# A change to a kernel

A Trainium2 kernel in raw Bass. Each change is traced through the code before it is run; then its result is given, and at the end why.

## The inputs

The reference program's inputs, by name, type and shape:

~~~text
L0_attn_x: float32 [4, 2048, 256]
L0_attn_qkv_w: float32 [256, 768]
L0_attn_qkv_b: float32 [768]
L0_attn_out_w: float32 [256, 256]
L0_attn_out_b: float32 [256]
L0_ffn_gate_w: float32 [16, 256]
L0_ffn_gate_bias: float32 [16]
L0_ffn_w1: float32 [16, 192, 256]
L0_ffn_w2: float32 [16, 256, 192]
L0_ffn_w3: float32 [16, 192, 256]
L0_ffn_ws1: float32 [192, 256]
L0_ffn_ws2: float32 [256, 192]
L0_ffn_ws3: float32 [192, 256]
L0_c: float32 [4, 256]
L0_wmod: float32 [256, 1536]
~~~

## The kernel

This version passes the check below. Parts that the changes do not touch are left out, as marked.

~~~python
from contextlib import ExitStack
import numpy as np
import concourse.bass as bass
from concourse import mybir
F32 = mybir.dt.float32
I32 = mybir.dt.int32
U32 = mybir.dt.uint32
BF16 = mybir.dt.bfloat16
ALU = mybir.AluOpType
ACT = mybir.ActivationFunctionType
AX = mybir.AxisListType
B, T, D, H, HD = 4, 2048, 256, 16, 16
N = B * T
NT = N // 128
E, I, G = 16, 192, 4
NE = E + 1
TOPK = 4
PARTS = 2
FIRST = (0, 32)
TILES = (32, 32)
MT = max(TILES)
NI = tuple(n * TOPK + E - 1 for n in TILES)
BIG = 1e30
EPS = 1e-5
class Queues:
    ENGINES = ("sync", "tensor", "vector", "scalar", "gpsimd")
    def __init__(self, nc, ctx):
        self.nc, self.ctx = nc, ctx
        self.q = {e: [] for e in self.ENGINES}
        self.sem, self.count = {}, {}
    def add(self, engine, fn, after=(), mark=None, dma=False):
        if mark is not None:
            if mark not in self.sem:
                self.sem[mark] = self.ctx.enter_context(self.nc.semaphore(mark))
                self.count[mark] = 0
            self.count[mark] += 16 if dma else 1
        flat = [x for t in after if t is not None for x in ([t] if isinstance(t[0], str) else t)]
        self.q[engine].append((fn, tuple(flat), mark, 16 if dma else 1))
        return None if mark is None else (mark, self.count[mark])
    def everything(self):
        return list(self.count.items())
    def pause(self, engine, tokens):
        self.q[engine].append((None, tuple(tokens), None, 0))
    def play(self, engine, eng):
        seen = {}
        for fn, after, mark, inc in self.q[engine]:
# ... lines 47 to 55 left out
class Arena:
    def __init__(self, nc, start):
        self.nc, self.at, self.n = nc, start, 0
    def __call__(self, name, shape, dt):
        size = int(np.prod(shape[1:])) * (2 if dt == BF16 else 4)
        size = (size + 31) // 32 * 32
        t = self.nc.alloc_sbuf_tensor_at(name, shape, dt, offset=self.at)
        self.at += size
        return t
def program(nc, x, wqk, wv, bqk, bv, wo, ob, gw, gbias, w13, w2, cT, wmod, ropec, ropes, consts, fconst, out):
    def scratch(name, shape, dt=F32):
        return nc.dram_tensor(name, shape, dt, kind="Internal").ap()
    parts_d = scratch("qk_parts", [B, H, 2, 3, HD, T], BF16)
    v_d = scratch("v_rows", [B, 4, 128, T // 128, 68])
# ... lines 70 to 72 left out
    mod_d = scratch("mod_rows", [4, B, D])
# ... lines 74 to 76 left out
    with ExitStack() as ctx:
        Q = Queues(nc, ctx)
        PB = ctx.enter_context(nc.psum_tensor("PB", [128, 8, 512], F32))
        A = Arena(nc, (int(nc.sbuf_base) + 31) // 32 * 32)
        ident = A("ident", [128, 128], F32)
        identb = A("identb", [128, 128], BF16)
        m1 = A("m1", [128, 128], BF16)
        mhalf = A("mhalf", [128, 4], F32)
        mT = A("mT", [128, 4, 4], F32)
        obB = A("obB", [128, 256], F32)
        wo_s = A("wo_s", [128, 4, 256], F32)
        phase_start = A.at
        wm_s = A("wm_s", [128, 2, 1536], F32)
        cT_s = A("cT_s", [128, 2, 4], F32)
        ce = A("ce", [128, 2, 4], F32)
        cd = A("cd", [128, 2, 4], F32)
        cr = A("cr", [128, 2, 4], F32)
        sc = A("sc", [128, 2, 4], F32)
        scb = A("scb", [128, 2, 4, 128], F32)
        cons = A("cons", [128, 2, 128], F32)
        graw = A("graw", [1, 4, 4, 256], F32)
        gneg = A("gneg", [1, 4, 256], F32)
        gsg = A("gsg", [1, 4, 256], F32)
        wqk_s = A("wqk_s", [128, 2, 512], F32)
        wv_s = A("wv_s", [128, 2, 256], F32)
        bqk_s = A("bqk_s", [128, 4], F32)
        bvB = A("bvB", [128, 256], F32)
        rC = A("rC", [128, T], F32)
        rS = A("rS", [128, T], F32)
        xt = A("xt", [128, 2, 4, 256], F32)
        st6 = A("st6", [128, 2, 4, 6], F32)
        mv = A("mv", [128, 2, 4, 2], F32)
        ve = A("ve", [128, 2, 4], F32)
        rstd = A("rstd", [128, 2, 4], F32)
        xn = A("xn", [128, 2, 4, 256], F32)
        hT = A("hT", [128, 2, 2, 512], F32)
        ta = A("ta", [128, 2, 512], F32)
        tb = A("tb", [128, 2, 512], F32)
        r = A("r", [128, 2, 4, 512], F32)
        pe_ = A("pe_", [128, 2, 4, 512], F32)
        pt = A("pt", [128, 2, 3, 4, 512], BF16)
        vst = A("vst", [128, 2, 4, 4, 68], F32)
        def load(dst, src, mark, after=()):
            return Q.add("sync", lambda e: e.dma_start(dst, src), after=after, mark=mark, dma=True)
        load(cT_s[:, :, :], cT, "l_mod")
        load(cons[:, :, :], consts, "l_mod")
        t_mod = load(wm_s[:, :, :], wmod.rearrange("(k p) n -> p k n", p=128), "l_mod")
        xch = x.rearrange("(c t p) d -> c p t d", t=4, p=128)
        x_free = [None, None]
        tx = {}
        def load_x(c):
            tx[c] = load(xt[:, c % 2], xch[c], f"l_x{c % 2}", [x_free[c % 2]])
        load_x(0)
        load_x(1)
        load(wqk_s[:, :, :], wqk.rearrange("(k p) n -> p k n", p=128), "l_w")
        load(wv_s[:, :, :], wv.rearrange("(k p) n -> p k n", p=128), "l_w")
        load(bqk_s[:, :], bqk, "l_w")
        load(bvB[:, :], bv.partition_broadcast(128), "l_w")
        load(obB[:, :], ob.partition_broadcast(128), "l_w")
        load(wo_s[:, :, :], wo, "l_w")
        load(rC[:, :], ropec, "l_w")
        t_w = load(rS[:, :], ropes, "l_w")
        t = Q.add("scalar", lambda e: e.activation(ce[:, :, :], cT_s[:, :, :], ACT.Exp, scale=-1.0),
                  after=[t_mod], mark="c_exp")
        t = Q.add("vector", lambda e: e.tensor_scalar(cd[:, :, :], ce[:, :, :], 1.0, None, ALU.add), after=[t, t_mod], mark="c_v")
        t = Q.add("vector", lambda e: e.reciprocal(cr[:, :, :], cd[:, :, :]), after=[t], mark="c_v")
        t = t_sc = Q.add("vector", lambda e: e.tensor_tensor(sc[:, :, :], cT_s[:, :, :], cr[:, :, :], ALU.mult), after=[t], mark="c_v")
        Q.add("vector", lambda e: e.tensor_copy(ident[:, :], cons[:, 0, :]), mark="c_k")
        Q.add("vector", lambda e: e.tensor_copy(identb[:, :], cons[:, 0, :]), mark="c_k")
        Q.add("vector", lambda e: e.tensor_copy(m1[:, :], cons[:, 1, :]), mark="c_k")
        t_k = Q.add("vector", lambda e: e.memset(mhalf[:, :], -0.5), mark="c_k")
        Q.add("vector", lambda e: e.memset(vst[:, :, :, :, :], 1.0), mark="c_k")
        t_vst = ("c_k", Q.count["c_k"])
        for n, (kind, f) in enumerate([(k, f) for k in (0, 1) for f in (0, 1)]):
            for k in (0, 1):
                col = kind * 256 + f * 128
                t = Q.add("tensor", lambda e, n=n, k=k, col=col: e.matmul(
                    PB[:, 7, 4 * n:4 * n + 4], wm_s[:, k, col:col + 128], sc[:, k, :], start=k == 0, stop=k == 1),
                    after=[t_mod, t_sc], mark="m_mod")
        t = Q.add("vector", lambda e: e.tensor_copy(mT[:, :, :], PB[:, 7, 0:16].rearrange("p (n b) -> p n b", b=4)),
                  after=[t], mark="c_m")
        t_mT = Q.add("vector", lambda e: e.tensor_scalar(mT[:, 2:4, :], mT[:, 2:4, :], 1.0, None, ALU.add), after=[t], mark="c_m")
        t_gate = t_mT
        for n, kind in enumerate((2, 5, 3, 4)):
            for b in range(4):
                for k in (0, 1):
                    t = Q.add("tensor", lambda e, k=k, b=b, kind=kind, n=n: e.matmul(
                        PB[0:1, 3 + b // 2 + 2 * (n % 2), 256 * (b % 2):256 * (b % 2) + 256], sc[:, k, b:b + 1],
                        wm_s[:, k, kind * 256:kind * 256 + 256], start=k == 0, stop=k == 1), after=[t_gate], mark="m_gate")
            src = PB[0:1, 3 + 2 * (n % 2):5 + 2 * (n % 2), :].rearrange("p a (b d) -> p (a b) d", d=256)
            dst = graw[:, n]
            if n == 3:
                t = Q.add("vector", lambda e, dst=dst, src=src: e.tensor_scalar(dst, src, 1.0, None, ALU.add), after=[t], mark="c_g")
            else:
                t = Q.add("vector", lambda e, dst=dst, src=src: e.tensor_copy(dst, src), after=[t], mark="c_g")
            if n < 2:
                t = Q.add("vector", lambda e, dst=dst: e.tensor_scalar(gneg[:, :, :], dst, -1.0, None, ALU.mult), after=[t], mark="c_g")
                t = Q.add("vector", lambda e, dst=dst: e.tensor_scalar(gsg[:, :, :], dst, 0.0, 2.0, ALU.is_ge, ALU.mult), after=[t], mark="c_g")
                t = Q.add("vector", lambda e, dst=dst: e.tensor_tensor(gneg[:, :, :], dst, gneg[:, :, :], ALU.max), after=[t], mark="c_g")
                t = Q.add("vector", lambda e: e.tensor_scalar(gneg[:, :, :], gneg[:, :, :], 0.25, None, ALU.max), after=[t], mark="c_g")
                t = Q.add("vector", lambda e, dst=dst: e.scalar_tensor_tensor(
                    out=dst, in0=gsg[:, :, :], scalar=-1.0, in1=gneg[:, :, :], op0=ALU.add, op1=ALU.mult), after=[t], mark="c_g")
            t_gate = t
        t_modd = Q.add("sync", lambda e: e.dma_start(mod_d.rearrange("(o n) b d -> o n b d", o=1), graw[:, :, :, :]),
                       after=[t], mark="w_mod", dma=True)
        tp_free = [None, None]
        qk_free = [None] * 4
        v_free = [None] * 2
        hT_free = [None, None]
        r_free = [None, None]
        pe_free = [None, None]
        pt_free = [None, None]
        vst_free = [None, None]
        xn_free = [None, None]
        ro = [None, None]
        now = {}
        def p_norm(c):
            s = c % 2
            for i in range(4):
                t = Q.add("vector", lambda e, i=i: e.bn_stats(st6[:, s, i, :], xt[:, s, i, :]), after=[tx[c]], mark="ln")
            for i in range(4):
                t = Q.add("vector", lambda e, i=i: e.bn_aggr(mv[:, s, i, :], st6[:, s, i, :]), after=[t], mark="ln")
            t = Q.add("vector", lambda e: e.tensor_scalar(ve[:, s, :], mv[:, s, :, 1], EPS, None, ALU.add), after=[t], mark="ln")
            now["rs", c] = Q.add("gpsimd", lambda e: e.tensor_tensor(rstd[:, s, :], ve[:, s, :], mhalf[:, :], ALU.pow),
                                 after=[t, t_k], mark="rs")
        def p_rows(c):
            s, b = c % 2, c // 4
            for i in range(4):
                t = Q.add("vector", lambda e, i=i: e.tensor_scalar(
                    xn[:, s, i, :], xt[:, s, i, :], mv[:, s, i, 0:1], rstd[:, s, i:i + 1], ALU.subtract, ALU.mult),
                    after=[now["rs", c], xn_free[s]], mark="xn")
            x_free[s] = t
            if c + 2 < 16:
                load_x(c + 2)
            for f in (0, 1):
                for i in range(4):
                    tt = Q.add("tensor", lambda e, i=i, f=f: e.transpose(
                        PB[:, f, 128 * i:128 * i + 128], xn[:, s, i, 128 * f:128 * f + 128], ident[:, :]),
                        after=[t, t_k, tp_free[f]], mark="tp")
                th = Q.add("scalar", lambda e, f=f: e.activation(
                    hT[:, s, f, :], PB[:, f, :], ACT.Identity, bias=mT[:, f, b:b + 1], scale=mT[:, 2 + f, b:b + 1]),
                    after=[tt, t_mT, hT_free[s]], mark="hT")
                tp_free[f] = th
            xn_free[s] = tt
            now["hT", c] = th
        def p_qkv(c):
            s, b, tok = c % 2, c // 4, (c % 4) * 512
            th = now["hT", c]
            for z in (0, 1):
                tq = []
                for m in (2 * z, 2 * z + 1):
                    for f in (0, 1):
                        t = Q.add("tensor", lambda e, m=m, f=f: e.matmul(
                            PB[:, 2 + m, :], wqk_s[:, f, 128 * m:128 * m + 128], hT[:, s, f, :], start=f == 0, stop=f == 1),
                            after=[th, t_w, qk_free[m], t_gate], mark="qk")
                    tq.append(t)
                lo, hi = 2 + 2 * z, 3 + 2 * z
                C, S = rC[:, tok:tok + 512], rS[:, tok:tok + 512]
                def rot(dst, bank, tab):
                    return lambda e: e.scalar_tensor_tensor(out=dst, in0=PB[:, bank, :], scalar=bqk_s[:, bank - 2:bank - 1],
                                                            in1=tab, op0=ALU.add, op1=ALU.mult)
                for half, (tl, th_, op) in enumerate(((C, S, ALU.subtract), (S, C, ALU.add))):
                    Q.add("vector", rot(ta[:, half], lo, tl), after=[tq[0], ro[half]], mark="rot")
                    t = Q.add("vector", rot(tb[:, half], hi, th_), after=[tq[1]], mark="rot")
                    ro[half] = Q.add("gpsimd", lambda e, half=half, z=z, op=op: e.tensor_tensor(
                        r[:, s, 2 * z + half, :], ta[:, half], tb[:, half], op), after=[t, r_free[s]], mark="rsum")
                qk_free[2 * z] = qk_free[2 * z + 1] = t
            for m in range(2):
                for i in (2 * m, 2 * m + 1):
                    for f in (0, 1):
                        t = Q.add("tensor", lambda e, m=m, i=i, f=f: e.matmul(
                            PB[:, 6 + m, 256 * (i % 2):256 * (i % 2) + 256], hT[:, s, f, 128 * i:128 * i + 128],
                            wv_s[:, f, :], start=f == 0, stop=f == 1), after=[th, v_free[m]], mark="v")
                for i in (2 * m, 2 * m + 1):
                    v_free[m] = Q.add("vector", lambda e, m=m, i=i: e.tensor_tensor(
                        vst[:, s, :, i, :].rearrange("p g (h d) -> p g h d", d=17)[:, :, :, 0:16],
                        PB[:, 6 + m, 256 * (i % 2):256 * (i % 2) + 256].rearrange("p (g h d) -> p g h d", g=4, d=16),
                        bvB[:, :].rearrange("p (g h d) -> p g h d", g=4, d=16), ALU.add),
                        after=[t, vst_free[s], t_w, t_vst], mark="vb")
            hT_free[s] = t
            vst_free[s] = Q.add("sync", lambda e: e.dma_start(
                v_d[b].rearrange("g p t e -> p g t e")[:, :, 4 * (c % 4):4 * (c % 4) + 4, :], vst[:, s]),
                after=[v_free[1]], mark=f"w_v{s}", dma=True)
            now["r", c] = ro[1]
        def p_hi(c):
            s = c % 2
            t = Q.add("scalar", lambda e: e.activation(pt[:, s, 0], r[:, s], ACT.Copy), after=[now["r", c], pt_free[s]], mark="p_hi")
            r_free[s] = now["rest", c] = Q.add("gpsimd", lambda e: e.tensor_tensor(pe_[:, s], r[:, s], pt[:, s, 0], ALU.subtract),
                                               after=[t, pe_free[s]], mark="p_rest")
        def p_lo(c):
            s, b, tok = c % 2, c // 4, (c % 4) * 512
            t = Q.add("scalar", lambda e: e.activation(pt[:, s, 1], pe_[:, s], ACT.Copy), after=[now["rest", c]], mark="p_mid")
            t = pe_free[s] = Q.add("vector", lambda e: e.tensor_tensor(pt[:, s, 2], pe_[:, s], pt[:, s, 1], ALU.subtract),
                                   after=[t], mark="p_lo")
            for z in (0, 1):
                for k in range(3):
                    for half in (0, 1):
                        dst = parts_d[b, :, z, k, 8 * half:8 * half + 8, tok:tok + 512]
                        pt_free[s] = Q.add("sync", lambda e, k=k, z=z, half=half, dst=dst: e.dma_start(
                            dst, pt[:, s, k, 2 * z + half, :]), after=[t], mark=f"w_p{s}", dma=True)
        stages = ((p_rows, 1), (p_qkv, 2), (p_lo, 4), (p_hi, 3), (p_norm, 0))
        for it in range(16 + 4):
            for stage, d in stages:
                if 0 <= it - d < 16:
                    stage(it - d)
        done_p = Q.everything()
        A.at = phase_start
        L = A("L", [128, NT, 16], F32)
# ... lines 285 to 289 left out
        FC = MT + NI[0] + 1 + 1 + 2 * E
# ... lines 291 to 295 left out
        mx = A("mx", [128, 4, 16, 4], F32)
        nm = A("nm", [128, 4, 16], F32)
        nh = A("nh", [16, 2, 2, 128], BF16)
        XI = 5
# ... lines 300 to 309 left out
        R = {n: A(n, [128, MT, 16], F32) for n in ("sg", "sb_", "rk", "cm", "sa")}
# ... lines 311 to 318 left out
        ON = A("ON", [128, 4, T], F32)
        qo_at = A.at
        QO = A("QO", [98, 3, 4, T], BF16)
        ko_at = A.at
        KO = A("KO", [98, 3, 4, T], BF16)
        v_at = A.at
        V = A("V", [128, 2, 16, 68], F32)
        NP = 5
        P = A("P", [128, NP, 2, 512], F32)
        for e in Q.ENGINES:
            Q.pause(e, done_p)
        t_mx = Q.add("vector", lambda e: e.memset(mx[:, :, :, :], -3.0e38), mark="a_mx")
        t_ones = Q.add("gpsimd", lambda e: e.memset(KO[96:98, :, :, :], 1.0), mark="a_ones")
        t_o0 = Q.add("vector", lambda e: e.memset(PB[:, 7, :], 0.0), mark="a_o0")
        Q.pause("vector", [t_mx, t_o0])
        def load_g(g, after):
            b, h0, s = g // 4, 4 * (g % 4), (g + 2) % 3
            for dst, z, plan in ((QO, 0, ((0, 0, 3), (48, 0, 2), (80, 0, 1))),
                                 (KO, 1, ((0, 0, 1), (16, 0, 1), (32, 0, 1), (48, 1, 1), (64, 1, 1), (80, 2, 1)))):
                for row, k, n in plan:
                    t = load(dst[row:row + 16 * n, s], parts_d[b, h0:h0 + 4, z, k:k + n].rearrange("h k d t -> (k d) h t"), f"l_g{s}", after)
            return t
        def load_v(g, after):
            return load(V[:, g % 2], v_d[g // 4, g % 4], f"l_v{g % 2}", after)
        units = [0]
        unit_read = []
        unit_banks = [4, 5, 6]
# ... lines 346 to 358 left out
        loaded = {}
# ... lines 360 to 376 left out
                            now["mx"] = Q.add("vector", lambda e: e.tensor_reduce(
                                mx[:, j, t, kc:kc + 1], PB[:, bank, 0:n], AX.X, ALU.max), after=[tk], mark="mx")
# ... lines 379 to 381 left out
                    now["nm"] = Q.add("vector", lambda e: e.tensor_reduce(nm[:, j, :], mx[:, j], AX.X, ALU.max, negate=True),
                                      after=[now["mx"]], mark="nm")
# ... lines 384 to 398 left out
        on_tok = {}
# ... lines 400 to 596 left out
        for g in range(3):
# ... lines 598 to 603 left out
        def load_w13(part):
            lo, hi = part
            for f in (0, 1):
                t_ew["w13"] = load(W13[f][:, lo:hi], w13[f, :, lo:hi], "l_ew", [done_g[14]])
        for emit in max_units(0):
            emit()
# ... lines 610 to 778 left out
        def drain(f):
            for _ in f:
                pass
# ... lines 782 to 800 left out
        A.at = qo_at + NE * 2 * I * 4
        W2 = [A("W20", [128, NE, 256], F32)]
        GB = A("GB", [128, 4, 256], F32)
        assert A.at <= ko_at
        A.at = ko_at + NE * 2 * I * 4
# ... lines 806 to 809 left out
        A.at = v_at
# ... lines 811 to 814 left out
        XS = 6
        xs = A("xs", [128, XS, 256], F32)
        yg = A("yg", [128, 2, 4, 256], F32)
        A.at = on_at
# ... lines 819 to 822 left out
        for lo, hi in ((0, 6), (6, 12), (12, NE)):
# ... lines 824 to 855 left out
        RB = 8
# ... lines 857 to 951 left out
        count = [0]
# ... lines 953 to 993 left out
        def _(eng):
            Q.play("sync", eng)
# ... lines 996 to 1000 left out
        def _(eng):
            Q.play("vector", eng)
        @block.scalar
        def _(eng):
            Q.play("scalar", eng)
        @block.gpsimd
        def _(eng):
            Q.play("gpsimd", eng)
def tables():
# ... lines 1010 to 1014 left out
    cons = np.zeros((128, 2, 128), np.float32)
# ... lines 1016 to 1024 left out
    return np.ascontiguousarray(np.tile(c, (16, 1))), np.ascontiguousarray(np.tile(s, (16, 1))), cons, fcon
def kernel(L0_attn_x, L0_attn_qkv_w, L0_attn_qkv_b, L0_attn_out_w, L0_attn_out_b, L0_ffn_gate_w, L0_ffn_gate_bias,
# ... lines 1027 to 1030 left out
    qkv_w, qkv_b = np.asarray(L0_attn_qkv_w), np.asarray(L0_attn_qkv_b)
    head = np.arange(H)[:, None] * HD
    cols = [(z * D + head + 2 * np.arange(8)[None, :] + o).reshape(-1) for z in (0, 1) for o in (0, 1)]
    wo = np.zeros((4, 4, 32, D), np.float32)
    wo[:, :, 0:HD, :] = np.asarray(L0_attn_out_w).reshape(4, 4, HD, D)
    w1 = np.concatenate([np.asarray(L0_ffn_w1), np.asarray(L0_ffn_ws1)[None]], 0)
# ... lines 1037 to 1039 left out
    ropec, ropes, cons, fcon = tables()
    arrays = {
# ... lines 1042 to 1045 left out
        "bv": a(qkv_b[2 * D:]),
# ... lines 1047 to 1060 left out
    args = {n: nc.dram_tensor(f"in_{n}", v.shape, mybir.dt.from_np(v.dtype), kind="ExternalInput").ap()
            for n, v in arrays.items()}
    args["out"] = nc.dram_tensor("out_0", (N, D), F32, kind="ExternalOutput").ap()
# ... lines 1064 to 1067 left out
~~~

## The check

Each version is built for the chip and then run in the instruction-level simulator with its race detector on. The run must end, and the outputs must be finite and agree with the reference within bounds. A version can fail by a data race, a semaphore race, a deadlock, NaN or inf, wrong values, a read of memory that it has not written, or a refusal by the build. The simulator fills memory that was never written with NaN and refuses most reads of bytes that still belong to an earlier tile.

## Change 1, to the kernel above

~~~diff
--- before.py
+++ after.py
@@ -54,11 +54,11 @@
             if mark is not None:
                 ins.then_inc(self.sem[mark], inc)
 class Arena:
-    def __init__(self, nc, start):
-        self.nc, self.at, self.n = nc, start, 0
+    def __init__(self, nc, at, end=None):
+        self.nc, self.at, self.end = nc, at, end
     def __call__(self, name, shape, dt):
-        size = int(np.prod(shape[1:])) * (2 if dt == BF16 else 4)
-        size = (size + 31) // 32 * 32
+        size = (int(np.prod(shape[1:])) * (2 if dt == BF16 else 4) + 31) // 32 * 32
+        assert self.end is None or self.at + size <= self.end, name
         t = self.nc.alloc_sbuf_tensor_at(name, shape, dt, offset=self.at)
         self.at += size
         return t
@@ -85,202 +85,10 @@
         mT = A("mT", [128, 4, 4], F32)
         obB = A("obB", [128, 256], F32)
         wo_s = A("wo_s", [128, 4, 256], F32)
-        phase_start = A.at
-        wm_s = A("wm_s", [128, 2, 1536], F32)
-        cT_s = A("cT_s", [128, 2, 4], F32)
-        ce = A("ce", [128, 2, 4], F32)
-        cd = A("cd", [128, 2, 4], F32)
-        cr = A("cr", [128, 2, 4], F32)
-        sc = A("sc", [128, 2, 4], F32)
-        scb = A("scb", [128, 2, 4, 128], F32)
-        cons = A("cons", [128, 2, 128], F32)
-        graw = A("graw", [1, 4, 4, 256], F32)
-        gneg = A("gneg", [1, 4, 256], F32)
-        gsg = A("gsg", [1, 4, 256], F32)
-        wqk_s = A("wqk_s", [128, 2, 512], F32)
-        wv_s = A("wv_s", [128, 2, 256], F32)
-        bqk_s = A("bqk_s", [128, 4], F32)
-        bvB = A("bvB", [128, 256], F32)
-        rC = A("rC", [128, T], F32)
-        rS = A("rS", [128, T], F32)
-        xt = A("xt", [128, 2, 4, 256], F32)
-        st6 = A("st6", [128, 2, 4, 6], F32)
-        mv = A("mv", [128, 2, 4, 2], F32)
-        ve = A("ve", [128, 2, 4], F32)
-        rstd = A("rstd", [128, 2, 4], F32)
-        xn = A("xn", [128, 2, 4, 256], F32)
-        hT = A("hT", [128, 2, 2, 512], F32)
-        ta = A("ta", [128, 2, 512], F32)
-        tb = A("tb", [128, 2, 512], F32)
-        r = A("r", [128, 2, 4, 512], F32)
-        pe_ = A("pe_", [128, 2, 4, 512], F32)
-        pt = A("pt", [128, 2, 3, 4, 512], BF16)
-        vst = A("vst", [128, 2, 4, 4, 68], F32)
-        def load(dst, src, mark, after=()):
-            return Q.add("sync", lambda e: e.dma_start(dst, src), after=after, mark=mark, dma=True)
-        load(cT_s[:, :, :], cT, "l_mod")
-        load(cons[:, :, :], consts, "l_mod")
-        t_mod = load(wm_s[:, :, :], wmod.rearrange("(k p) n -> p k n", p=128), "l_mod")
-        xch = x.rearrange("(c t p) d -> c p t d", t=4, p=128)
-        x_free = [None, None]
-        tx = {}
-        def load_x(c):
-            tx[c] = load(xt[:, c % 2], xch[c], f"l_x{c % 2}", [x_free[c % 2]])
-        load_x(0)
-        load_x(1)
-        load(wqk_s[:, :, :], wqk.rearrange("(k p) n -> p k n", p=128), "l_w")
-        load(wv_s[:, :, :], wv.rearrange("(k p) n -> p k n", p=128), "l_w")
-        load(bqk_s[:, :], bqk, "l_w")
-        load(bvB[:, :], bv.partition_broadcast(128), "l_w")
-        load(obB[:, :], ob.partition_broadcast(128), "l_w")
-        load(wo_s[:, :, :], wo, "l_w")
-        load(rC[:, :], ropec, "l_w")
-        t_w = load(rS[:, :], ropes, "l_w")
-        t = Q.add("scalar", lambda e: e.activation(ce[:, :, :], cT_s[:, :, :], ACT.Exp, scale=-1.0),
-                  after=[t_mod], mark="c_exp")
-        t = Q.add("vector", lambda e: e.tensor_scalar(cd[:, :, :], ce[:, :, :], 1.0, None, ALU.add), after=[t, t_mod], mark="c_v")
-        t = Q.add("vector", lambda e: e.reciprocal(cr[:, :, :], cd[:, :, :]), after=[t], mark="c_v")
-        t = t_sc = Q.add("vector", lambda e: e.tensor_tensor(sc[:, :, :], cT_s[:, :, :], cr[:, :, :], ALU.mult), after=[t], mark="c_v")
-        Q.add("vector", lambda e: e.tensor_copy(ident[:, :], cons[:, 0, :]), mark="c_k")
-        Q.add("vector", lambda e: e.tensor_copy(identb[:, :], cons[:, 0, :]), mark="c_k")
-        Q.add("vector", lambda e: e.tensor_copy(m1[:, :], cons[:, 1, :]), mark="c_k")
-        t_k = Q.add("vector", lambda e: e.memset(mhalf[:, :], -0.5), mark="c_k")
-        Q.add("vector", lambda e: e.memset(vst[:, :, :, :, :], 1.0), mark="c_k")
-        t_vst = ("c_k", Q.count["c_k"])
-        for n, (kind, f) in enumerate([(k, f) for k in (0, 1) for f in (0, 1)]):
-            for k in (0, 1):
-                col = kind * 256 + f * 128
-                t = Q.add("tensor", lambda e, n=n, k=k, col=col: e.matmul(
-                    PB[:, 7, 4 * n:4 * n + 4], wm_s[:, k, col:col + 128], sc[:, k, :], start=k == 0, stop=k == 1),
-                    after=[t_mod, t_sc], mark="m_mod")
-        t = Q.add("vector", lambda e: e.tensor_copy(mT[:, :, :], PB[:, 7, 0:16].rearrange("p (n b) -> p n b", b=4)),
-                  after=[t], mark="c_m")
-        t_mT = Q.add("vector", lambda e: e.tensor_scalar(mT[:, 2:4, :], mT[:, 2:4, :], 1.0, None, ALU.add), after=[t], mark="c_m")
-        t_gate = t_mT
-        for n, kind in enumerate((2, 5, 3, 4)):
-            for b in range(4):
-                for k in (0, 1):
-                    t = Q.add("tensor", lambda e, k=k, b=b, kind=kind, n=n: e.matmul(
-                        PB[0:1, 3 + b // 2 + 2 * (n % 2), 256 * (b % 2):256 * (b % 2) + 256], sc[:, k, b:b + 1],
-                        wm_s[:, k, kind * 256:kind * 256 + 256], start=k == 0, stop=k == 1), after=[t_gate], mark="m_gate")
-            src = PB[0:1, 3 + 2 * (n % 2):5 + 2 * (n % 2), :].rearrange("p a (b d) -> p (a b) d", d=256)
-            dst = graw[:, n]
-            if n == 3:
-                t = Q.add("vector", lambda e, dst=dst, src=src: e.tensor_scalar(dst, src, 1.0, None, ALU.add), after=[t], mark="c_g")
-            else:
-                t = Q.add("vector", lambda e, dst=dst, src=src: e.tensor_copy(dst, src), after=[t], mark="c_g")
-            if n < 2:
-                t = Q.add("vector", lambda e, dst=dst: e.tensor_scalar(gneg[:, :, :], dst, -1.0, None, ALU.mult), after=[t], mark="c_g")
-                t = Q.add("vector", lambda e, dst=dst: e.tensor_scalar(gsg[:, :, :], dst, 0.0, 2.0, ALU.is_ge, ALU.mult), after=[t], mark="c_g")
-                t = Q.add("vector", lambda e, dst=dst: e.tensor_tensor(gneg[:, :, :], dst, gneg[:, :, :], ALU.max), after=[t], mark="c_g")
-                t = Q.add("vector", lambda e: e.tensor_scalar(gneg[:, :, :], gneg[:, :, :], 0.25, None, ALU.max), after=[t], mark="c_g")
-                t = Q.add("vector", lambda e, dst=dst: e.scalar_tensor_tensor(
-                    out=dst, in0=gsg[:, :, :], scalar=-1.0, in1=gneg[:, :, :], op0=ALU.add, op1=ALU.mult), after=[t], mark="c_g")
-            t_gate = t
-        t_modd = Q.add("sync", lambda e: e.dma_start(mod_d.rearrange("(o n) b d -> o n b d", o=1), graw[:, :, :, :]),
-                       after=[t], mark="w_mod", dma=True)
-        tp_free = [None, None]
-        qk_free = [None] * 4
-        v_free = [None] * 2
-        hT_free = [None, None]
-        r_free = [None, None]
-        pe_free = [None, None]
-        pt_free = [None, None]
-        vst_free = [None, None]
-        xn_free = [None, None]
-        ro = [None, None]
-        now = {}
-        def p_norm(c):
-            s = c % 2
-            for i in range(4):
-                t = Q.add("vector", lambda e, i=i: e.bn_stats(st6[:, s, i, :], xt[:, s, i, :]), after=[tx[c]], mark="ln")
-            for i in range(4):
-                t = Q.add("vector", lambda e, i=i: e.bn_aggr(mv[:, s, i, :], st6[:, s, i, :]), after=[t], mark="ln")
-            t = Q.add("vector", lambda e: e.tensor_scalar(ve[:, s, :], mv[:, s, :, 1], EPS, None, ALU.add), after=[t], mark="ln")
-            now["rs", c] = Q.add("gpsimd", lambda e: e.tensor_tensor(rstd[:, s, :], ve[:, s, :], mhalf[:, :], ALU.pow),
-                                 after=[t, t_k], mark="rs")
-        def p_rows(c):
-            s, b = c % 2, c // 4
-            for i in range(4):
-                t = Q.add("vector", lambda e, i=i: e.tensor_scalar(
-                    xn[:, s, i, :], xt[:, s, i, :], mv[:, s, i, 0:1], rstd[:, s, i:i + 1], ALU.subtract, ALU.mult),
-                    after=[now["rs", c], xn_free[s]], mark="xn")
-            x_free[s] = t
-            if c + 2 < 16:
-                load_x(c + 2)
-            for f in (0, 1):
-                for i in range(4):
-                    tt = Q.add("tensor", lambda e, i=i, f=f: e.transpose(
-                        PB[:, f, 128 * i:128 * i + 128], xn[:, s, i, 128 * f:128 * f + 128], ident[:, :]),
-                        after=[t, t_k, tp_free[f]], mark="tp")
-                th = Q.add("scalar", lambda e, f=f: e.activation(
-                    hT[:, s, f, :], PB[:, f, :], ACT.Identity, bias=mT[:, f, b:b + 1], scale=mT[:, 2 + f, b:b + 1]),
-                    after=[tt, t_mT, hT_free[s]], mark="hT")
-                tp_free[f] = th
-            xn_free[s] = tt
-            now["hT", c] = th
-        def p_qkv(c):
-            s, b, tok = c % 2, c // 4, (c % 4) * 512
-            th = now["hT", c]
-            for z in (0, 1):
-                tq = []
-                for m in (2 * z, 2 * z + 1):
-                    for f in (0, 1):
-                        t = Q.add("tensor", lambda e, m=m, f=f: e.matmul(
-                            PB[:, 2 + m, :], wqk_s[:, f, 128 * m:128 * m + 128], hT[:, s, f, :], start=f == 0, stop=f == 1),
-                            after=[th, t_w, qk_free[m], t_gate], mark="qk")
-                    tq.append(t)
-                lo, hi = 2 + 2 * z, 3 + 2 * z
-                C, S = rC[:, tok:tok + 512], rS[:, tok:tok + 512]
-                def rot(dst, bank, tab):
-                    return lambda e: e.scalar_tensor_tensor(out=dst, in0=PB[:, bank, :], scalar=bqk_s[:, bank - 2:bank - 1],
-                                                            in1=tab, op0=ALU.add, op1=ALU.mult)
-                for half, (tl, th_, op) in enumerate(((C, S, ALU.subtract), (S, C, ALU.add))):
-                    Q.add("vector", rot(ta[:, half], lo, tl), after=[tq[0], ro[half]], mark="rot")
-                    t = Q.add("vector", rot(tb[:, half], hi, th_), after=[tq[1]], mark="rot")
-                    ro[half] = Q.add("gpsimd", lambda e, half=half, z=z, op=op: e.tensor_tensor(
-                        r[:, s, 2 * z + half, :], ta[:, half], tb[:, half], op), after=[t, r_free[s]], mark="rsum")
-                qk_free[2 * z] = qk_free[2 * z + 1] = t
-            for m in range(2):
-                for i in (2 * m, 2 * m + 1):
-                    for f in (0, 1):
-                        t = Q.add("tensor", lambda e, m=m, i=i, f=f: e.matmul(
-                            PB[:, 6 + m, 256 * (i % 2):256 * (i % 2) + 256], hT[:, s, f, 128 * i:128 * i + 128],
-                            wv_s[:, f, :], start=f == 0, stop=f == 1), after=[th, v_free[m]], mark="v")
-                for i in (2 * m, 2 * m + 1):
-                    v_free[m] = Q.add("vector", lambda e, m=m, i=i: e.tensor_tensor(
-                        vst[:, s, :, i, :].rearrange("p g (h d) -> p g h d", d=17)[:, :, :, 0:16],
-                        PB[:, 6 + m, 256 * (i % 2):256 * (i % 2) + 256].rearrange("p (g h d) -> p g h d", g=4, d=16),
-                        bvB[:, :].rearrange("p (g h d) -> p g h d", g=4, d=16), ALU.add),
-                        after=[t, vst_free[s], t_w, t_vst], mark="vb")
-            hT_free[s] = t
-            vst_free[s] = Q.add("sync", lambda e: e.dma_start(
-                v_d[b].rearrange("g p t e -> p g t e")[:, :, 4 * (c % 4):4 * (c % 4) + 4, :], vst[:, s]),
-                after=[v_free[1]], mark=f"w_v{s}", dma=True)
-            now["r", c] = ro[1]
-        def p_hi(c):
-            s = c % 2
-            t = Q.add("scalar", lambda e: e.activation(pt[:, s, 0], r[:, s], ACT.Copy), after=[now["r", c], pt_free[s]], mark="p_hi")
-            r_free[s] = now["rest", c] = Q.add("gpsimd", lambda e: e.tensor_tensor(pe_[:, s], r[:, s], pt[:, s, 0], ALU.subtract),
-                                               after=[t, pe_free[s]], mark="p_rest")
-        def p_lo(c):
-            s, b, tok = c % 2, c // 4, (c % 4) * 512
-            t = Q.add("scalar", lambda e: e.activation(pt[:, s, 1], pe_[:, s], ACT.Copy), after=[now["rest", c]], mark="p_mid")
-            t = pe_free[s] = Q.add("vector", lambda e: e.tensor_tensor(pt[:, s, 2], pe_[:, s], pt[:, s, 1], ALU.subtract),
-                                   after=[t], mark="p_lo")
-            for z in (0, 1):
-                for k in range(3):
-                    for half in (0, 1):
-                        dst = parts_d[b, :, z, k, 8 * half:8 * half + 8, tok:tok + 512]
-                        pt_free[s] = Q.add("sync", lambda e, k=k, z=z, half=half, dst=dst: e.dma_start(
-                            dst, pt[:, s, k, 2 * z + half, :]), after=[t], mark=f"w_p{s}", dma=True)
-        stages = ((p_rows, 1), (p_qkv, 2), (p_lo, 4), (p_hi, 3), (p_norm, 0))
-        for it in range(16 + 4):
-            for stage, d in stages:
-                if 0 <= it - d < 16:
-                    stage(it - d)
-        done_p = Q.everything()
-        A.at = phase_start
+        mx = A("mx", [128, 4, 16, 4], F32)
+        nm = A("nm", [128, 4, 16], F32)
+        nh = A("nh", [16, 2, 2, 128], BF16)
+        nh_end = A.at
         L = A("L", [128, NT, 16], F32)
         sidu = A("sidu", [128, NT, 4], U32)
         wts = A("wts", [128, NT, 4], F32)
@@ -293,9 +101,6 @@
         d16 = A("d16", [128, 2, 16], F32)
         r16 = A("r16", [128, 2, 16], F32)
         rden = A("rden", [128, 2, 512], F32)
-        mx = A("mx", [128, 4, 16, 4], F32)
-        nm = A("nm", [128, 4, 16], F32)
-        nh = A("nh", [16, 2, 2, 128], BF16)
         XI = 5
         xin = A("xin", [128, XI, 256], F32)
         xo = A("xo", [128, 2, 256], F32)
@@ -325,12 +130,10 @@
         V = A("V", [128, 2, 16, 68], F32)
         NP = 5
         P = A("P", [128, NP, 2, 512], F32)
-        for e in Q.ENGINES:
-            Q.pause(e, done_p)
-        t_mx = Q.add("vector", lambda e: e.memset(mx[:, :, :, :], -3.0e38), mark="a_mx")
-        t_ones = Q.add("gpsimd", lambda e: e.memset(KO[96:98, :, :, :], 1.0), mark="a_ones")
-        t_o0 = Q.add("vector", lambda e: e.memset(PB[:, 7, :], 0.0), mark="a_o0")
-        Q.pause("vector", [t_mx, t_o0])
+        assert A.at <= int(nc.sbuf_usable_end)
+        def load(dst, src, mark, after=()):
+            return Q.add("sync", lambda e: e.dma_start(dst, src), after=after, mark=mark, dma=True)
+        now = {}
         def load_g(g, after):
             b, h0, s = g // 4, 4 * (g % 4), (g + 2) % 3
             for dst, z, plan in ((QO, 0, ((0, 0, 3), (48, 0, 2), (80, 0, 1))),
@@ -342,7 +145,7 @@
             return load(V[:, g % 2], v_d[g // 4, g % 4], f"l_v{g % 2}", after)
         units = [0]
         unit_read = []
-        unit_banks = [4, 5, 6]
+        unit_banks = [1, 7]
         bank7 = [None]
         def unit_bank():
             u = units[0]
@@ -396,6 +199,253 @@
                             QO[96 + k:97 + k, s, j, :].rearrange("o (t q) -> o t q", q=128),
                             nh[:, j % 2, k, :]), after=[tk, loaded[g]], mark=f"w_nm{j}", dma=True)
                 yield turn
+        set2 = 2 * 4 * T * 2
+        pools = [Arena(nc, nh_end, qo_at + set2), Arena(nc, qo_at + 3 * set2 // 2, ko_at + set2),
+                 Arena(nc, ko_at + 3 * set2 // 2, int(nc.sbuf_usable_end))]
+        def A_(name, shape, dt):
+            size = (int(np.prod(shape[1:])) * (2 if dt == BF16 else 4) + 31) // 32 * 32
+            pool = next(p for p in pools if p.at + size <= p.end)
+            return pool(name, shape, dt)
+        wm_s = A_("wm_s", [128, 2, 1536], F32)
+        cT_s = A_("cT_s", [128, 2, 4], F32)
+        ce = A_("ce", [128, 2, 4], F32)
+        cd = A_("cd", [128, 2, 4], F32)
+        cr = A_("cr", [128, 2, 4], F32)
+        sc = A_("sc", [128, 2, 4], F32)
+        cons = A_("cons", [128, 2, 128], F32)
+        graw = A_("graw", [4, 4, 256], F32)
+        gneg = A_("gneg", [4, 2, 256], F32)
+        gsg = A_("gsg", [4, 2, 256], F32)
+        wqk_s = A_("wqk_s", [128, 2, 512], F32)
+        wv_s = A_("wv_s", [128, 2, 256], F32)
+        bqk_s = A_("bqk_s", [128, 4], F32)
+        bv_s = A_("bv_s", [128, 4], F32)
+        bvB = A_("bvB", [128, 4, 128], F32)
+        pt = A_("pt", [128, 2, 3, 4, 512], BF16)
+        r = A_("r", [128, 2, 4, 512], F32)
+        pe_ = A_("pe_", [128, 2, 4, 512], F32)
+        rC = A_("rC", [128, T], F32)
+        rS = A_("rS", [128, T], F32)
+        xt = A_("xt", [128, 2, 4, 256], F32)
+        xn = A_("xn", [128, 2, 4, 256], F32)
+        hT = A_("hT", [128, 2, 2, 512], F32)
+        ta = A_("ta", [128, 2, 512], F32)
+        tb = A_("tb", [128, 2, 512], F32)
+        vst = A_("vst", [128, 2, 4, 4, 68], F32)
+        st6 = A_("st6", [128, 2, 4, 6], F32)
+        mv = A_("mv", [128, 2, 4, 2], F32)
+        ve = A_("ve", [128, 2, 4], F32)
+        rstd = A_("rstd", [128, 2, 4], F32)
+        xch = x.rearrange("(c t p) d -> c p t d", t=4, p=128)
+        x_free = [None, None]
+        tx = {}
+        def load_x(c):
+            tx[c] = load(xt[:, c % 2], xch[c], f"l_x{c % 2}", [x_free[c % 2]])
+        load(cT_s[:, :, :], cT, "l_mod")
+        t_cons = load(cons[:, :, :], consts, "l_mod")
+        load_x(0)
+        t_wm = load(wm_s[:, :, :], wmod.rearrange("(k p) n -> p k n", p=128), "l_wm")
+        load_x(1)
+        load(wqk_s[:, :, :], wqk.rearrange("(k p) n -> p k n", p=128), "l_w")
+        load(wv_s[:, :, :], wv.rearrange("(k p) n -> p k n", p=128), "l_w")
+        load(bqk_s[:, :], bqk, "l_w")
+        load(rC[:, :], ropec, "l_w")
+        t_w = load(rS[:, :], ropes, "l_w")
+        load(bv_s[:, :], bv, "l_o")
+        load(obB[:, :], ob.partition_broadcast(128), "l_o")
+        t_o = load(wo_s[:, :, :], wo, "l_o")
+        t = Q.add("scalar", lambda e: e.activation(ce[:, :, :], cT_s[:, :, :], ACT.Exp, scale=-1.0),
+                  after=[t_cons], mark="c_exp")
+        t = Q.add("vector", lambda e: e.tensor_scalar(cd[:, :, :], ce[:, :, :], 1.0, None, ALU.add), after=[t, t_cons], mark="c_v")
+        t = Q.add("vector", lambda e: e.reciprocal(cr[:, :, :], cd[:, :, :]), after=[t], mark="c_v")
+        t_sc = Q.add("vector", lambda e: e.tensor_tensor(sc[:, :, :], cT_s[:, :, :], cr[:, :, :], ALU.mult), after=[t], mark="c_v")
+        Q.add("vector", lambda e: e.tensor_copy(ident[:, :], cons[:, 0, :]), mark="c_k")
+        Q.add("vector", lambda e: e.tensor_copy(identb[:, :], cons[:, 0, :]), mark="c_k")
+        Q.add("vector", lambda e: e.tensor_copy(m1[:, :], cons[:, 1, :]), mark="c_k")
+        t_mx = Q.add("vector", lambda e: e.memset(mx[:, :, :, :], -3.0e38), mark="c_k")
+        t_k = Q.add("vector", lambda e: e.memset(mhalf[:, :], -0.5), mark="c_k")
+        Q.pause("vector", [t_mx])
+        t_vst = Q.add("gpsimd", lambda e: e.memset(vst[:, :, :, :, :], 1.0), mark="c_p")
+        t_ones = Q.add("gpsimd", lambda e: e.memset(KO[96:98, 2, :, :], 1.0), mark="c_p")
+        def p_mod():
+            for n, (kind, f) in enumerate([(k, f) for k in (0, 1) for f in (0, 1)]):
+                for k in (0, 1):
+                    col = kind * 256 + f * 128
+                    t = Q.add("tensor", lambda e, n=n, k=k, col=col: e.matmul(
+                        PB[:, 7, 4 * n:4 * n + 4], wm_s[:, k, col:col + 128], sc[:, k, :], start=k == 0, stop=k == 1),
+                        after=[t_wm, t_sc], mark="m_mod")
+            t = Q.add("vector", lambda e: e.tensor_copy(mT[:, :, :], PB[:, 7, 0:16].rearrange("p (n b) -> p n b", b=4)),
+                      after=[t], mark="c_m")
+            return Q.add("vector", lambda e: e.tensor_scalar(mT[:, 2:4, :], mT[:, 2:4, :], 1.0, None, ALU.add), after=[t], mark="c_m")
+        def p_gates():
+            for n, kind in enumerate((2, 5, 3, 4)):
+                for k in (0, 1):
+                    t = Q.add("tensor", lambda e, k=k, kind=kind, n=n: e.matmul(
+                        PB[0:4, 1 + 5 * (n // 2), 256 * (n % 2):256 * (n % 2) + 256], sc[:, k, :],
+                        wm_s[:, k, kind * 256:kind * 256 + 256], start=k == 0, stop=k == 1), mark="m_gate")
+            gate, two = graw[:, 0:2, :], PB[0:4, 6, :].rearrange("p (n d) -> p n d", d=256)
+            t = Q.add("vector", lambda e: e.tensor_copy(gate, PB[0:4, 1, :].rearrange("p (n d) -> p n d", d=256)), after=[t], mark="c_g")
+            Q.add("vector", lambda e: e.tensor_copy(graw[:, 2, :], two[:, 0, :]), mark="c_g")
+            Q.add("vector", lambda e: e.tensor_scalar(graw[:, 3, :], two[:, 1, :], 1.0, None, ALU.add), mark="c_g")
+            t = Q.add("vector", lambda e: e.tensor_scalar(gneg[:, :, :], gate, -1.0, None, ALU.mult), after=[t], mark="c_g")
+            Q.add("vector", lambda e: e.tensor_scalar(gsg[:, :, :], gate, 0.0, 2.0, ALU.is_ge, ALU.mult), mark="c_g")
+            t = Q.add("vector", lambda e: e.tensor_tensor(gneg[:, :, :], gate, gneg[:, :, :], ALU.max), after=[t], mark="c_g")
+            t = Q.add("vector", lambda e: e.tensor_scalar(gneg[:, :, :], gneg[:, :, :], 0.25, None, ALU.max), after=[t], mark="c_g")
+            t = Q.add("vector", lambda e: e.scalar_tensor_tensor(
+                out=gate, in0=gsg[:, :, :], scalar=-1.0, in1=gneg[:, :, :], op0=ALU.add, op1=ALU.mult), after=[t], mark="c_g")
+            Q.add("sync", lambda e: e.dma_start(mod_d.rearrange("n b d -> b n d"), graw[:, :, :]), after=[t], mark="w_mod", dma=True)
+            tb_ = Q.add("gpsimd", lambda e: e.tensor_copy(bvB[:, :, :], bv_s[:, :].unsqueeze(2).broadcast_to([128, 4, 128])),
+                        after=[t_o], mark="c_b")
+            for gi in range(4):
+                to = Q.add("tensor", lambda e, gi=gi: e.matmul(PB[:, 7, 256:512], bvB[:, gi, :], wo_s[:, gi, :],
+                                                               start=gi == 0, stop=gi == 3), after=[tb_, t_mT], mark="m_bv")
+            to = Q.add("vector", lambda e: e.tensor_tensor(obB[:, :], obB[:, :], PB[:, 7, 256:512], ALU.add), after=[to], mark="c_ob")
+            unit_read.extend([t, to])
+            units[0] = 2
+            v_free[0] = t
+        tp_free = [None]
+        qk_free = [None] * 4
+        v_free = [None]
+        hT_free = [None, None]
+        r_free = [None, None]
+        pe_free = [None, None]
+        pt_free = [None, None]
+        vst_free = [None, None]
+        xn_free = [None, None]
+        ro = [None, None]
+        def p_norm(c):
+            s = c % 2
+            for i in range(4):
+                t = Q.add("vector", lambda e, i=i: e.bn_stats(st6[:, s, i, :], xt[:, s, i, :]), after=[tx[c]], mark="ln")
+            for i in range(4):
+                t = Q.add("vector", lambda e, i=i: e.bn_aggr(mv[:, s, i, :], st6[:, s, i, :]), after=[t], mark="ln")
+            t = Q.add("vector", lambda e: e.tensor_scalar(ve[:, s, :], mv[:, s, :, 1], EPS, None, ALU.add), after=[t], mark="ln")
+            now["rs", c] = Q.add("gpsimd", lambda e: e.tensor_tensor(rstd[:, s, :], ve[:, s, :], mhalf[:, :], ALU.pow),
+                                 after=[t, t_k], mark="rs")
+        def p_rows(c):
+            s = c % 2
+            for i in range(4):
+                t = Q.add("vector", lambda e, i=i: e.tensor_scalar(
+                    xn[:, s, i, :], xt[:, s, i, :], mv[:, s, i, 0:1], rstd[:, s, i:i + 1], ALU.subtract, ALU.mult),
+                    after=[now["rs", c], xn_free[s]], mark="xn")
+            x_free[s] = now["xn", c] = t
+            if c + 2 < 16:
+                load_x(c + 2)
+        def p_turn(c, f):
+            s, b = c % 2, c // 4
+            for i in range(4):
+                tt = Q.add("tensor", lambda e, i=i: e.transpose(
+                    PB[:, 0, 128 * i:128 * i + 128], xn[:, s, i, 128 * f:128 * f + 128], ident[:, :]),
+                    after=[now["xn", c], t_k, tp_free[0]], mark="tp")
+            tp_free[0] = now["hT", c] = Q.add("scalar", lambda e: e.activation(
+                hT[:, s, f, :], PB[:, 0, :], ACT.Identity, bias=mT[:, f, b:b + 1], scale=mT[:, 2 + f, b:b + 1]),
+                after=[tt, t_mT, hT_free[s]], mark="hT")
+            xn_free[s] = tt
+        def p_qkv(c, between):
+            s, b, tok = c % 2, c // 4, (c % 4) * 512
+            th = now["hT", c]
+            C, S = rC[:, tok:tok + 512], rS[:, tok:tok + 512]
+            def rot(dst, bank, tab):
+                return lambda e: e.scalar_tensor_tensor(out=dst, in0=PB[:, bank, :], scalar=bqk_s[:, bank - 2:bank - 1],
+                                                        in1=tab, op0=ALU.add, op1=ALU.mult)
+            for z in (0, 1):
+                tq = []
+                for m in (2 * z, 2 * z + 1):
+                    for f in (0, 1):
+                        t = Q.add("tensor", lambda e, m=m, f=f: e.matmul(
+                            PB[:, 2 + m, :], wqk_s[:, f, 128 * m:128 * m + 128], hT[:, s, f, :], start=f == 0, stop=f == 1),
+                            after=[th, t_w, qk_free[m]], mark="qk")
+                    tq.append(t)
+                    between(4 * z + m % 2)
+                lo, hi = 2 + 2 * z, 3 + 2 * z
+                for half, (tl, th_, op) in enumerate(((C, S, ALU.subtract), (S, C, ALU.add))):
+                    Q.add("vector", rot(ta[:, half], lo, tl), after=[tq[0], ro[half]], mark="rot")
+                    t = Q.add("vector", rot(tb[:, half], hi, th_), after=[tq[1]], mark="rot")
+                    ro[half] = Q.add("gpsimd", lambda e, half=half, z=z, op=op: e.tensor_tensor(
+                        r[:, s, 2 * z + half, :], ta[:, half], tb[:, half], op), after=[t, r_free[s]], mark="rsum")
+                    if half == 0:
+                        between(4 * z + 2)
+                qk_free[2 * z] = qk_free[2 * z + 1] = t
+                for i in (2 * z, 2 * z + 1):
+                    for f in (0, 1):
+                        t = Q.add("tensor", lambda e, i=i, f=f: e.matmul(
+                            PB[:, 6, 256 * (i % 2):256 * (i % 2) + 256], hT[:, s, f, 128 * i:128 * i + 128],
+                            wv_s[:, f, :], start=f == 0, stop=f == 1), after=[th, v_free[0]], mark="v")
+                for i in (2 * z, 2 * z + 1):
+                    v_free[0] = Q.add("scalar", lambda e, i=i: e.activation(
+                        vst[:, s, :, i, :].rearrange("p g (h d) -> p g h d", d=17)[:, :, :, 0:16],
+                        PB[:, 6, 256 * (i % 2):256 * (i % 2) + 256].rearrange("p (g h d) -> p g h d", g=4, d=16), ACT.Copy),
+                        after=[t, vst_free[s], t_vst], mark="vb")
+                between(4 * z + 3)
+            hT_free[s] = t
+            vst_free[s] = Q.add("sync", lambda e: e.dma_start(
+                v_d[b].rearrange("g p t e -> p g t e")[:, :, 4 * (c % 4):4 * (c % 4) + 4, :], vst[:, s]),
+                after=[v_free[0]], mark=f"w_v{s}", dma=True)
+            now["r", c] = ro[1]
+        def p_hi(c):
+            s = c % 2
+            t = Q.add("scalar", lambda e: e.activation(pt[:, s, 0], r[:, s], ACT.Copy), after=[now["r", c], pt_free[s]], mark="p_hi")
+            r_free[s] = now["rest", c] = Q.add("gpsimd", lambda e: e.tensor_tensor(pe_[:, s], r[:, s], pt[:, s, 0], ALU.subtract),
+                                               after=[t, pe_free[s]], mark="p_rest")
+        def p_lo(c):
+            s, b, tok = c % 2, c // 4, (c % 4) * 512
+            t = Q.add("scalar", lambda e: e.activation(pt[:, s, 1], pe_[:, s], ACT.Copy), after=[now["rest", c]], mark="p_mid")
+            eng = "vector" if c < OWN else "gpsimd"
+            t = pe_free[s] = Q.add(eng, lambda e: e.tensor_tensor(pt[:, s, 2], pe_[:, s], pt[:, s, 1], ALU.subtract),
+                                   after=[t], mark=f"p_lo_{eng}")
+            for z in (0, 1):
+                for k in range(3):
+                    for half in (0, 1):
+                        dst = parts_d[b, :, z, k, 8 * half:8 * half + 8, tok:tok + 512]
+                        pt_free[s] = Q.add("sync", lambda e, k=k, z=z, half=half, dst=dst: e.dma_start(
+                            dst, pt[:, s, k, 2 * z + half, :]), after=[t], mark=f"w_p{s}", dma=True)
+        OWN = 5
+        p_norm(0)
+        t_mT = p_mod()
+        first = []
+        steps = [0]
+        def fill(it):
+            if first:
+                steps[0] += 1
+                while mu0 and len(mu0) > first[0] - min(first[0], first[0] * steps[0] // 82):
+                    mu0.pop(0)()
+        mu0 = []
+        for it in range(1, 16 + 4):
+            if it - 1 < 16:
+                p_rows(it - 1)
+                p_turn(it - 1, 0)
+                if it < 16:
+                    p_norm(it)
+            if it == 1:
+                p_gates()
+            if 0 <= it - 2 < 16:
+                def between(k, it=it):
+                    if k == 0 and it - 1 < 16:
+                        p_turn(it - 1, 1)
+                    fill(it)
+                p_qkv(it - 2, between)
+            else:
+                if it - 1 < 16:
+                    p_turn(it - 1, 1)
+                for _ in range(4):
+                    fill(it)
+            if 0 <= it - 3 < 16:
+                p_hi(it - 3)
+            if 0 <= it - 4 < 16:
+                p_lo(it - 4)
+            if it == 4 + 3:
+                loaded[0] = load_g(0, pt_free)
+                mu0.extend(max_units(0))
+                first.append(len(mu0))
+        while mu0:
+            mu0.pop(0)()
+        done_p = Q.everything()
+        for e in Q.ENGINES:
+            Q.pause(e, done_p)
+        t_ones = Q.add("gpsimd", lambda e: e.memset(KO[96:98, 0:2, :, :], 1.0), mark="a_ones")
+        t_o0 = Q.add("vector", lambda e: e.memset(PB[:, 7, :], 0.0), mark="a_o0")
+        Q.pause("vector", [t_o0])
+        unit_banks[:] = [4, 5, 6]
         on_tok = {}
         proj_tok = {}
         xin_free = [None] * XI
@@ -594,7 +644,7 @@
                     loaded_v[g + 1] = load_v(g + 1, [done_g[g - 1]] if g > 0 else [])
                 if g == 15 and 9 <= i < 9 + 3 * len(w_parts) and i % 3 == 0:
                     load_w13(w_parts[(i - 9) // 3])
-        for g in range(3):
+        for g in (1, 2):
             loaded[g] = load_g(g, [])
         loaded_v[0] = load_v(0, [])
         W13 = [nc.alloc_sbuf_tensor_at(f"W13{f}", [128, NE, 2 * I], F32, offset=at) for f, at in ((0, qo_at), (1, ko_at))]
@@ -605,8 +655,6 @@
             lo, hi = part
             for f in (0, 1):
                 t_ew["w13"] = load(W13[f][:, lo:hi], w13[f, :, lo:hi], "l_ew", [done_g[14]])
-        for emit in max_units(0):
-            emit()
         ready = {}
         t_tail = {}
         hs_free = [None] * 3
@@ -1033,6 +1081,8 @@
     cols = [(z * D + head + 2 * np.arange(8)[None, :] + o).reshape(-1) for z in (0, 1) for o in (0, 1)]
     wo = np.zeros((4, 4, 32, D), np.float32)
     wo[:, :, 0:HD, :] = np.asarray(L0_attn_out_w).reshape(4, 4, HD, D)
+    bv = np.zeros((4, 4, 32), np.float32)
+    bv[:, :, 0:HD] = qkv_b[2 * D:].reshape(4, 4, HD)
     w1 = np.concatenate([np.asarray(L0_ffn_w1), np.asarray(L0_ffn_ws1)[None]], 0)
     w3 = np.concatenate([np.asarray(L0_ffn_w3), np.asarray(L0_ffn_ws3)[None]], 0)
     w2 = np.concatenate([np.asarray(L0_ffn_w2), np.asarray(L0_ffn_ws2)[None]], 0)
@@ -1043,7 +1093,7 @@
         "wqk": a(qkv_w[:, np.concatenate(cols)]),
         "wv": a(qkv_w[:, 2 * D:]),
         "bqk": a(np.stack([qkv_b[c] for c in cols], 1)),
-        "bv": a(qkv_b[2 * D:]),
+        "bv": a(bv.reshape(4, 128).T),
         "wo": a(wo.reshape(4, 128, D).transpose(1, 0, 2)),
         "ob": a(np.asarray(L0_attn_out_b)),
         "gw": a(np.asarray(L0_ffn_gate_w).T),
~~~

### Trace

1. Hunks in order.
- `Arena` gains `end` and an assert.
- The first phase leaves its place; `mx`, `nm`, `nh` move up; `nh_end`.
- The `done_p` pauses, `t_mx`, `t_ones`, `t_o0` leave; an assert on `sbuf_usable_end`; `load`, `now`.
- `unit_banks = [1, 7]`.
- Large hunk: three `pools`, `A_`; loads on `l_mod`, `l_wm`, `l_w`, `l_o`; `p_mod`, `p_gates` (banks 1, 6, 7), `p_turn` (bank 0), `p_qkv` (banks 2 to 6); `max_units(0)` interleaved; final pause; banks `[4, 5, 6]`.
- `load_g` for `g in (1, 2)`; the later `max_units(0)` is removed.
- Host `bv` becomes [128, 4].

2. Do the pools overlap live data? `set2` = 2·4·2048·2 = 32768 bytes. `QO` is [98, 3, 4, T] bf16, 16384 bytes a set. Pool 0 ends at `qo_at`+32768, pool 1 begins at `qo_at`+49152 = `ko_at` and ends at `ko_at`+32768, pool 2 begins at `ko_at`+49152. `load_g(0)` has s = (0+2)%3 = 2, so sets 2 of `QO` and `KO` lie outside all pools, as do `mx`, `nm`, `nh`. Pool 0 holds at least `ON` plus two sets, 65536 bytes; the rest of its size is in lines left out, so the total cannot be formed. The later names are written only behind `done_p`.

3. Constants. `cons` is read by the vector copies without a token, but `cd` before them waits `t_cons` (`l_mod` = 32, both loads). `Q.pause("vector", [t_mx])` waits `c_k` ≥ 4; `t_k` is 5 and guards `ident` and `mhalf`. `t_o` is `l_o` = 48, the full count; `tb_` waits it, the `m_bv` matmuls wait `tb_`, and the `obB` add waits them, which chains `wo_s` and `obB` to their loads. `wv_s` is read by `v` matmuls queued behind `qk` matmuls that waited `t_w` = 80.

4. `mod_d` and bias. `graw` is now [b, n, d] and the store uses `"n b d -> b n d"`, shapes 4×4×256 on both sides. `bvB[p, gi, q]` = `bv_s[p, gi]`, so the four matmuls give Σ bv·wo on every partition, added to `obB`; the host reshape `bv.reshape(4, 128).T` matches the layout of `wo`. Softmax weights sum to one, so the folding is equivalent provided the left-out projection adds `obB` once. The gate matmuls carry no `after`, yet follow `p_mod` matmuls that waited `t_wm` and `t_sc`. Groups n = 0, 1 share bank 1 one after the other, each closed before the next start; the Trainium skill, PSUM — Partial Sum Buffer, states that the first-matmul flag clears status bits and not data, so n = 0's sum survives.

5. Vector neighbours in `p_gates`. The `gsg` line has no `after`; the `gneg` line before it waited for the copy into `gate` (`c_g` = 1). The max waits `c_g` ≥ 4, the clamp ≥ 6, the final op ≥ 7, which counts past `gsg` (5) and the writes of `graw[:, 2:4]` (2, 3). The DMA waits 8. `v_free[0] = t` holds the first `v` matmul off bank 6 until 8, after the reads of `two`.

6. Banks 1 and 7 for the units. `unit_read` = [gate end, `obB` add], `units[0] = 2`; unit 2 maps to bank 1 if the index is u % 2, unit 3 to bank 7, each with a matching reader token. `unit_bank` and `max_units` are partly and `unit` wholly left out, including the `bank7` handling; the switch to three banks sits behind a full pause. The `m_bv` matmuls wait `t_mT`, closing bank 7 against the `mT` copy.

7. Bank 0. Order at it = 1: `p_turn(0,0)`, then `p_turn(0,1)`; each set of transposes waits `tp_free[0]`, the previous `hT` activation. At it = 2: `p_turn(1,0)`, then `p_qkv(0)` takes `th = now["hT", 0]`, the f = 1 activation of it = 1; `between(0)` emits `p_turn(1,1)`. `hT_free[s]`: `p_turn(2,0)` at it = 3 waits the last `v` matmul of chunk 0 from it = 2. `xn_free[0]` is the f = 1 transpose of chunk 0 when `p_rows(2)` runs. At it = 17, `p_qkv(15)` skips `p_turn`, whose f = 1 ran at it = 16.

8. `load_x` and statistics. `p_rows(c)` issues `load_x(c+2)` behind `x_free`; `p_norm(it)` rewrites `mv[:, s]` of chunk it−2, whose `xn` ops lie earlier on vector. `bn_stats` waits `tx[c]`, which waited those `xn` ops, so `mv`, `ve` and `rstd` are chained.

9. Bank 6 and `vst`. z = 0 matmuls wait `v_free[0]`, the last scalar copy of the previous pair; the two copies wait the last matmul `t`, `vst_free[s]`, `t_vst` (`c_p` = 1). Both readers are on scalar, so no second engine reads the bank in `p_qkv`. The store waits the last copy. The destination view is [128, 4, 4, 16], the same pattern vector had; fp32 PSUM into SBUF is legal for ScalarE.

10. `p_hi` and `p_lo` swapped places: before, `p_lo` ran ahead of `p_hi` within an iteration; now `p_hi(it-3)` precedes `p_lo(it-4)`. These have opposite slots. `p_hi(2)` at it = 5 needs `pt_free[0]` and `pe_free[0]` from `p_lo(0)`, emitted at it = 4. That holds. `r_free[0]`: `p_qkv(2)` at it = 4 follows `p_hi(0)` at it = 3. `p_mid(c)` waits `rest(c)`, which waited `p_hi(c)`, which waited the stores out of `pt[:, s]`. `pe_free` is a vector token up to c = 4 and a gpsimd token afterwards; both are waited on.

11. Semaphores `w_p0`, `w_p1` gain a new waiter. At it = 7, `p_lo(3)` is emitted, then `load_g(0, pt_free)` waits `w_p0` ≥ 2·12·16 = 384 and `w_p1` ≥ 384 (chunks 0, 2 and 1, 3: all of batch 0). Could later increments fill the count? The Trainium skill, DMA: Bandwidth & Descriptors, warns of that for DMAs sharing a semaphore. Chunk 4's stores are queued at it = 8 on sync, behind this wait, so only the 24 intended stores each can count. `after` is consumed as the list's contents inside `Q.add`.

12. `fill`. From it = 8 to 17, 8 calls each (k = 0 to 7) give 80; it = 18 and 19 add 4 each, 88 ≥ 82, so `mu0` drains. The `w_nm` DMAs on gpsimd wait on unit work that depends only on earlier-emitted instructions; every token names something already queued, so no cycle forms. `t_ones` is `("c_p", 2)` while `max_units(0)` is emitted and covers `KO[96:98, 2]`; sets 0 and 1 are set after the pause. The memset begins at partition 96 as before. `QO[96:98, 2]` is written by the `nh` stores after `loaded[0]`. `identb`, `m1`, `mx` are ordered through `t_k`, already waited on by tensor, and the vector pause.

13. Removed waits. The old all-engine pause returns before bank 7's memset and `load_g(1)`, `load_g(2)`, `load_v(0)`, which overwrite pool bytes. `done_p` now includes the unit marks too.

14. Weighing. No printed line leaves a fault open. The riskiest new access is the first unit matmuls into banks 1 and 7, closed by `unit_read.extend([t, to])` with `units[0] = 2`, followed by the early `load_g(0, pt_free)`, closed by the counts of step 11. Residual risks are a race inside the left-out unit code and pool space that could not be summed. The version is expected to pass.

Verdict before the run: it passes the check (chance of passing: 66 in 100).

### Result

The version failed with a data race.

~~~text
RaceCondition: Serialization hazard (Pool instruction with Q7 core 6 writing SBUF partitions 96-111 then Pool instruction with Q7 core 0 writing SBUF partitions 96-111): the earlier instruction is Pool instruction #5 and engine Pool is only synchronized with Pool instructions through #4 when the current instruction issues; two Q7 cores both reading, or both writing, the same 16 SBUF partitions at the same time can corrupt data and hang the Pool engine (seen on trn2 hardware). Make the Pool engine wait for the earlier instruction's completion before it issues the current one.
Earlier instruction:
I-45712 :  PL Memset out=[dt.float32@vst_126_set:[[2176, 128], [1, 2176]]] mode=Const constant=1065353216  update:S[c_p]++1
Current instruction:
I-45713 :  PL Memset out=[dt.bfloat16@KO_98_set+2375680:[[24576, 2], [1, 8192]]] mode=Const constant=16256  update:S[c_p]++1
~~~

## Trying a fix

The message's earlier instruction is the `vst` memset (`t_vst`): it covers 128 partitions, so Q7 core 6 writes 96-111. The current one is the new `t_ones` memset of `KO[96:98, 2]`; cores count from its start partition 96, so core 0 writes there. Both raise `c_p`, but `t_ones` has no `after`, and Pool is synchronized only through #4, not #5. The change placed the two side by side. The repair here supplies Pool waits on both sides of the short memset: `rstd` for chunk 0, Pool's next write, uses core 6 again and waits only for vector tokens. The later `KO[96:98, 0:2]` memset follows the full pause, but what orders the Pool work behind it is in left-out lines, so it gets a wait too.

~~~diff
--- before.py
+++ after.py
@@ -267,5 +267,6 @@
         Q.pause("vector", [t_mx])
         t_vst = Q.add("gpsimd", lambda e: e.memset(vst[:, :, :, :, :], 1.0), mark="c_p")
-        t_ones = Q.add("gpsimd", lambda e: e.memset(KO[96:98, 2, :, :], 1.0), mark="c_p")
+        t_ones = Q.add("gpsimd", lambda e: e.memset(KO[96:98, 2, :, :], 1.0), after=[t_vst], mark="c_p")
+        Q.pause("gpsimd", [t_ones])
         def p_mod():
             for n, (kind, f) in enumerate([(k, f) for k in (0, 1) for f in (0, 1)]):
@@ -444,4 +445,5 @@
             Q.pause(e, done_p)
         t_ones = Q.add("gpsimd", lambda e: e.memset(KO[96:98, 0:2, :, :], 1.0), mark="a_ones")
+        Q.pause("gpsimd", [t_ones])
         t_o0 = Q.add("vector", lambda e: e.memset(PB[:, 7, :], 0.0), mark="a_o0")
         Q.pause("vector", [t_o0])
~~~

Pool now waits `c_p` ≥ 1 before the `KO` memset and ≥ 2 before `rstd`, and `a_ones` ≥ 1 after the second memset. Each wait names an increment already queued on Pool, so no cycle and no changed count arises. The second `c_p` increment is also ordered after the one that the `vb` copies count. The remaining risk is a second fault in the left-out unit code or the bank switch, hidden by this early stop. Chance of passing: 74 in 100.

The patched version passed the check.

The run confirms that the reported pair is cured: `after=[t_vst]` is a real completion wait, though the patched version was not run on a chip. The first pause orders `rstd`, which waits only for vector tokens. The second pause rests on a guess about left-out lines and may be more order than needed. Pool gives up issuing ahead past both short memsets; the change itself stays whole.

## Why change 1 failed

The deciding rule is the message's: two Q7 cores must not both read, or both write, the same 16 SBUF partitions at once, even where the bytes are disjoint. The Trainium skill, GPSIMD Engine Reference, states that consecutive Pool instructions are no barrier between cores. Earlier, vector filled `vst`, and `Q.pause(e, done_p)` stood before the `KO` memset. On trn2 such an overlap has been seen to corrupt data and hang the engine; whether these two meet depends on timing.

The trace in hindsight. Step 12 reached the line and closed it with "The memset begins at partition 96 as before." It took an unchanged start partition for unchanged safety and did not look at the preceding Pool instruction. Step 9 used `t_vst` only as a token for the scalar copies, and step 1 did not record that the `vst` memset moved from vector to gpsimd. Step 13 listed what the returning pause protects, but missed that the old pause also stood before the `KO` memset and that the new early one has none.

Step 14's "No printed line leaves a fault open" is therefore false. The two adjacent `Q.add("gpsimd", ...)` lines and the `rstd` line after them were enough to see where waits were missing. The counts of steps 2, 3, 5, 11 and 12 (32768, 80, 48, 8, 384, 88) recount correctly. The trace named no second fault, and the run of the patched version showed none.

To carry over. When a change moves or adds a gpsimd instruction with an SBUF operand that starts at another partition than an operand of a queue neighbour, so that different Q7 cores both read, or both write, the same 16 partitions, such as a memset starting at partition 96 beside a 128-partition one, check for a completion wait on both sides of it even where the bytes are disjoint. Check also whether a removed all-engine pause used to supply that wait.
